# Ordering of ScalarE and VectorE in the closing layer-norm tiles of the decoder block

A Trainium2 kernel in raw Bass, reviewed for correctness before it was run.

## The reference

~~~python
import numpy as np
import jax
import jax.numpy as jnp
def _softmax(x, axis=-1):
    return jax.nn.softmax(x, axis=axis)
def _gelu(x):
    return jax.nn.gelu(x, approximate=True)
def _silu(x):
    return jax.nn.silu(x)
def _sigmoid(x):
    return jax.nn.sigmoid(x)
def _layernorm(x, axis=-1, eps=1e-05):
    m = jnp.mean(x, axis=axis, keepdims=True)
    v = jnp.var(x, axis=axis, keepdims=True)
    return (x - m) / jnp.sqrt(v + eps)
def _scatter_add(tgt, idx, src, axis=0):
    return tgt.at[idx].add(src)
def _segment_sum(src, seg, n):
    return jax.ops.segment_sum(src, seg, n)
kernel_name = 'mk_decoder_postln_d1_seqx_r4_52bafe'
def setup_inputs(seed: int=0):
    np.random.seed(seed)
    _w = jnp.asarray
    def _rec_inputs():
        import jax
        import jax.numpy as jnp
        _rk = jax.random.key(seed)
        x = -0.0002928 + 1 * jax.random.normal(jax.random.fold_in(_rk, 1), (2, 1024, 256), jnp.float32)
        _lenS = 1024 - jax.random.randint(jax.random.fold_in(_rk, 7), (2,), 0, max(1, 1024 // 4) + 1, jnp.int32)
        _lenS2 = 64 - jax.random.randint(jax.random.fold_in(_rk, 8), (2,), 0, max(1, 64 // 4) + 1, jnp.int32)
        _ctx_1024P = jax.random.normal(jax.random.fold_in(_rk, 11), (2, 16, 256), jnp.float32)
        _ctx_1024c = jax.random.dirichlet(jax.random.fold_in(_rk, 511), 0.3 * jnp.ones((16,), jnp.float32), (2, 64))
        _ctx_1024t = jnp.einsum('bsk,bkd->bsd', _ctx_1024c, _ctx_1024P)
        _ctx_1024t = _ctx_1024t * jax.lax.rsqrt(jnp.mean(jnp.square(_ctx_1024t)) + 1e-12) * 0.953939
        ctx_1024 = 4.13588e-05 + 0.999923 * (_ctx_1024t + 0.3 * jax.random.normal(jax.random.fold_in(_rk, 611), (2, 64, 256), jnp.float32))
        return (x, ctx_1024)
    x, ctx_1024 = _rec_inputs()
    def _L0_attn_setup():
        import jax, jax.numpy as jnp
        import numpy as np
        B, T, D_MODEL, D_STATE = (8, 512, 256, 64)
        key = jax.random.key(seed)
        ks = jax.random.split(key, 10)
        def lecun(k, shape):
            fan_in = shape[0]
            return jax.random.normal(k, shape, dtype=jnp.float32) / jnp.sqrt(jnp.float32(fan_in))
        return {'x': jax.random.normal(ks[0], (B, T, D_MODEL), dtype=jnp.float32), 'W_in': lecun(ks[1], (D_MODEL, D_STATE)), 'b_in': jnp.zeros((D_STATE,), dtype=jnp.float32), 'W_gate': lecun(ks[2], (D_MODEL, D_MODEL)), 'b_gate': jnp.zeros((D_MODEL,), dtype=jnp.float32), 'W_out': lecun(ks[3], (D_MODEL, D_MODEL)), 'b_out': jnp.zeros((D_MODEL,), dtype=jnp.float32), 'A': lecun(ks[4], (D_STATE, D_STATE)) * 0.1, 'Bm': lecun(ks[5], (D_STATE, D_STATE)), 'C': lecun(ks[6], (D_MODEL, D_STATE)), 'D': lecun(ks[7], (D_MODEL, D_STATE))}
    _L0_attn_all = _L0_attn_setup()
    _L0_attn_in = {k: v for k, v in _L0_attn_all.items() if k in ('W_in', 'b_in', 'W_gate', 'b_gate', 'W_out', 'b_out', 'A', 'Bm', 'C', 'D')}
    del _L0_attn_all
    def _L0_xattn_setup():
        import jax, jax.numpy as jnp
        import numpy as np
        import math
        EMBED_DIM = 256
        NUM_HEADS = 16
        D_K = EMBED_DIM // NUM_HEADS
        B, S_DEC, S_ENC = (4, 256, 512)
        key = jax.random.key(seed)
        ks = jax.random.split(key, 12)
        s = 1.0 / math.sqrt(EMBED_DIM)
        return {'Q_decoder': jax.random.normal(ks[0], (B, S_DEC, EMBED_DIM), jnp.float32), 'K_encoder': jax.random.normal(ks[1], (B, S_ENC, EMBED_DIM), jnp.float32), 'V_encoder': jax.random.normal(ks[2], (B, S_ENC, EMBED_DIM), jnp.float32), 'Wq': jax.random.normal(ks[3], (EMBED_DIM, EMBED_DIM), jnp.float32) * s, 'bq': jnp.zeros((EMBED_DIM,), jnp.float32), 'Wk': jax.random.normal(ks[4], (EMBED_DIM, EMBED_DIM), jnp.float32) * s, 'bk': jnp.zeros((EMBED_DIM,), jnp.float32), 'Wv': jax.random.normal(ks[5], (EMBED_DIM, EMBED_DIM), jnp.float32) * s, 'bv': jnp.zeros((EMBED_DIM,), jnp.float32), 'Wo': jax.random.normal(ks[6], (EMBED_DIM, EMBED_DIM), jnp.float32) * s, 'bo': jnp.zeros((EMBED_DIM,), jnp.float32)}
    _L0_xattn_all = _L0_xattn_setup()
    _L0_xattn_in = {k: v for k, v in _L0_xattn_all.items() if k in ('Wq', 'bq', 'Wk', 'bk', 'Wv', 'bv', 'Wo', 'bo')}
    del _L0_xattn_all
    def _L0_ffn_setup():
        import jax, jax.numpy as jnp
        import numpy as np
        B, S, H = (4, 512, 256)
        E = 8
        GS = 2
        NG = E // GS
        F = int(H * 4 * (2.0 / 3.0))
        key = jax.random.key(seed)
        ks = jax.random.split(key, 7)
        sc_h = 1.0 / np.sqrt(H)
        sc_f = 1.0 / np.sqrt(F)
        return {'x': jax.random.normal(ks[0], (B, S, H), dtype=jnp.float32), 'Wr': jax.random.normal(ks[1], (H, E), dtype=jnp.float32) * sc_h, 'br': jnp.zeros((E,), dtype=jnp.float32), 'W_up': jax.random.normal(ks[2], (NG, H, F), dtype=jnp.float32) * sc_h, 'b_up': jax.random.normal(ks[3], (NG, F), dtype=jnp.float32) * 0.01, 'W_down': jax.random.normal(ks[4], (E, F, H), dtype=jnp.float32) * sc_f, 'b_down': jax.random.normal(ks[5], (E, H), dtype=jnp.float32) * 0.01}
    _L0_ffn_all = _L0_ffn_setup()
    _L0_ffn_in = {k: v for k, v in _L0_ffn_all.items() if k in ('Wr', 'br', 'W_up', 'b_up', 'W_down', 'b_down')}
    del _L0_ffn_all
    return {'x': x, 'ctx_1024': ctx_1024, 'L0_attn_W_in': _L0_attn_in['W_in'], 'L0_attn_b_in': _L0_attn_in['b_in'], 'L0_attn_W_gate': _L0_attn_in['W_gate'], 'L0_attn_b_gate': _L0_attn_in['b_gate'], 'L0_attn_W_out': _L0_attn_in['W_out'], 'L0_attn_b_out': _L0_attn_in['b_out'], 'L0_attn_A': _L0_attn_in['A'], 'L0_attn_Bm': _L0_attn_in['Bm'], 'L0_attn_C': _L0_attn_in['C'], 'L0_attn_D': _L0_attn_in['D'], 'L0_xattn_Wq': _L0_xattn_in['Wq'], 'L0_xattn_bq': _L0_xattn_in['bq'], 'L0_xattn_Wk': _L0_xattn_in['Wk'], 'L0_xattn_bk': _L0_xattn_in['bk'], 'L0_xattn_Wv': _L0_xattn_in['Wv'], 'L0_xattn_bv': _L0_xattn_in['bv'], 'L0_xattn_Wo': _L0_xattn_in['Wo'], 'L0_xattn_bo': _L0_xattn_in['bo'], 'L0_ffn_Wr': _L0_ffn_in['Wr'], 'L0_ffn_br': _L0_ffn_in['br'], 'L0_ffn_W_up': _L0_ffn_in['W_up'], 'L0_ffn_b_up': _L0_ffn_in['b_up'], 'L0_ffn_W_down': _L0_ffn_in['W_down'], 'L0_ffn_b_down': _L0_ffn_in['b_down']}
def reference(x, ctx_1024, L0_attn_W_in, L0_attn_b_in, L0_attn_W_gate, L0_attn_b_gate, L0_attn_W_out, L0_attn_b_out, L0_attn_A, L0_attn_Bm, L0_attn_C, L0_attn_D, L0_xattn_Wq, L0_xattn_bq, L0_xattn_Wk, L0_xattn_bk, L0_xattn_Wv, L0_xattn_bv, L0_xattn_Wo, L0_xattn_bo, L0_ffn_Wr, L0_ffn_br, L0_ffn_W_up, L0_ffn_b_up, L0_ffn_W_down, L0_ffn_b_down):
    import jax
    import jax.numpy as jnp
    def _L0_attn_ref(x, W_in, b_in, W_gate, b_gate, W_out, b_out, A, Bm, C, D):
        import jax, jax.numpy as jnp
        import numpy as np
        B, T, D_MODEL, D_STATE = (8, 512, 256, 64)
        u = x @ W_in + b_in
        gate = jax.nn.sigmoid(x @ W_gate + b_gate)
        u_t_first = jnp.swapaxes(u, 0, 1)
        h0 = jnp.zeros((x.shape[0], A.shape[0]), dtype=x.dtype)
        def step(h, u_t):
            h = h @ A + u_t @ Bm
            return (h, h)
        _, hs = jax.lax.scan(step, h0, u_t_first)
        hs = jnp.swapaxes(hs, 0, 1)
        y = jnp.einsum('btn,dn->btd', hs, C) + jnp.einsum('btn,dn->btd', u, D)
        y = y * gate
        return y @ W_out + b_out
    def _L0_xattn_ref(Q_decoder, K_encoder, V_encoder, Wq, bq, Wk, bk, Wv, bv, Wo, bo):
        import jax, jax.numpy as jnp
        import numpy as np
        import math
        EMBED_DIM = 256
        NUM_HEADS = 16
        D_K = EMBED_DIM // NUM_HEADS
        B, S_DEC, S_ENC = (4, 256, 512)
        b, sd, d = Q_decoder.shape
        se = K_encoder.shape[1]
        Q = (Q_decoder @ Wq + bq).reshape(b, sd, NUM_HEADS, D_K).transpose(0, 2, 1, 3)
        K = (K_encoder @ Wk + bk).reshape(b, se, NUM_HEADS, D_K).transpose(0, 2, 1, 3)
        V = (V_encoder @ Wv + bv).reshape(b, se, NUM_HEADS, D_K).transpose(0, 2, 1, 3)
        scores = jnp.einsum('bhqd,bhkd->bhqk', Q, K) / math.sqrt(D_K)
        attn = jax.nn.softmax(scores, axis=-1)
        out = jnp.einsum('bhqk,bhkd->bhqd', attn, V)
        out = out.transpose(0, 2, 1, 3).reshape(b, sd, d)
        return out @ Wo + bo
    def _L0_ffn_ref(x, Wr, br, W_up, b_up, W_down, b_down):
        import jax, jax.numpy as jnp
        import numpy as np
        B, S, H = (4, 512, 256)
        E = 8
        GS = 2
        NG = E // GS
        F = int(H * 4 * (2.0 / 3.0))
        b, s, h = x.shape
        n_tok = b * s
        k = n_tok // E
        xf = x.reshape(n_tok, h)
        logits = xf @ Wr + br
        Sm = jax.nn.softmax(logits, axis=-1)
        G_t, idx_t = jax.lax.top_k(Sm.T, k)
        G = G_t.T
        idx = idx_t.T
        tokens = xf[idx]
        group = jnp.arange(E) // GS
        Wu = W_up[group]
        bu = b_up[group]
        mid = jax.nn.silu(jnp.einsum('keh,ehf->kef', tokens, Wu) + bu)
        out = jnp.einsum('kef,efh->keh', mid, W_down) + b_down
        y = jnp.zeros_like(xf).at[idx].add(G[..., None] * out)
        return y.reshape(b, s, h)
    x = _layernorm(x + _L0_attn_ref(x, L0_attn_W_in, L0_attn_b_in, L0_attn_W_gate, L0_attn_b_gate, L0_attn_W_out, L0_attn_b_out, L0_attn_A, L0_attn_Bm, L0_attn_C, L0_attn_D), axis=-1)
    x = _layernorm(x + _L0_xattn_ref(x, ctx_1024, ctx_1024, L0_xattn_Wq, L0_xattn_bq, L0_xattn_Wk, L0_xattn_bk, L0_xattn_Wv, L0_xattn_bv, L0_xattn_Wo, L0_xattn_bo), axis=-1)
    x = _layernorm(x + _L0_ffn_ref(x, L0_ffn_Wr, L0_ffn_br, L0_ffn_W_up, L0_ffn_b_up, L0_ffn_W_down, L0_ffn_b_down), axis=-1)
    return x
_drawn_inputs = setup_inputs
def setup_inputs(seed=0):
    import zlib
    import numpy as np
    out = dict(_drawn_inputs(seed))
    spreads = {'L0_attn_b_in': (0.0, 0.1),
     'L0_attn_b_gate': (0.0, 0.378),
     'L0_attn_b_out': (0.0, 0.1),
     'L0_xattn_bq': (0.0, 0.1),
     'L0_xattn_bk': (0.0, 2.0),
     'L0_xattn_bv': (0.0, 0.1),
     'L0_xattn_bo': (0.0, 0.1),
     'L0_ffn_br': (0.0, 0.1)}
    factors = {'L0_ffn_b_up': 25.417, 'L0_ffn_b_down': 8.0}
    for name, (base, spread) in spreads.items():
        noise = np.random.default_rng([zlib.crc32(name.encode()), seed]).standard_normal(out[name].shape)
        drawn = base * np.exp(spread * noise) if base else spread * noise
        out[name] = jnp.asarray(drawn.astype(out[name].dtype))
    for name, factor in factors.items():
        out[name] = (out[name] * factor).astype(out[name].dtype)
    return out
~~~

## The kernel before

This version failed with a data race:

~~~text
PsumBankConflict: PSUM bank conflict (core 0): Activation READ(bank5) and the earlier DVE READ(bank5) both use PSUM bank 5, partitions 0-31, and nothing orders them: the earlier instruction is DVE instruction #517 and engine Activation is only synchronized with DVE instructions through #516. Two engines may not access one 2048-byte PSUM bank within the same 32-partition quadrant at the same time, reads included and whether or not their bytes overlap (here partitions 0-127 on DVE and 0-127 on Activation): the bank is one single-ported RAM per partition and the hardware does not arbitrate. On trn2 the NEFF runs to completion and NRT reports TRAINIUM_NC_ERROR_TYPE_PSUM_COLLISION (NRT_EXEC_COMPLETED_WITH_ERR, code 1004), a colliding read can return corrupted data and a colliding Activation or DVE write is mostly dropped; measured for every pairing of a PE write, an Activation read or write and a DVE read or write in one block, clean across quadrants and across banks. Order the two with a semaphore wait, or put them on different banks. (neuron-cc's scheduler fences such pairs, in a pass concourse does not run; Tile serializes the accesses to each PSUM bank.)
[cut]
~~~

Parts that the change does not touch are left out, as marked.

~~~python
from contextlib import ExitStack
import concourse.bass as bass
from concourse import mybir
def decoder_block(
    nc, x, ctx, w_in, b_in, w_gate, b_gate, w_out, b_out, a_mat, b_mat, c_mat, d_mat,
    wq, bq, wk, bk, wv, bv, wo, bo, wr, br, w_up, b_up, w_down, b_down, out,
):
    F32, F32R, BF16 = mybir.dt.float32, mybir.dt.float32r, mybir.dt.bfloat16
    F16 = mybir.dt.float16
    I32, U32 = mybir.dt.int32, mybir.dt.uint32
    I16 = mybir.dt.int16
    ALU, ACT, AX = mybir.AluOpType, mybir.ActivationFunctionType, mybir.AxisListType
    B, T, D = x.shape
    P = 128
    KC = D // P
    TOK = B * T
    L = 8
    CH = T // L
    NT = TOK // P
    NB = 4
    BLK = TOK // NB
    TPB = BLK // P
    NS = w_in.shape[1]
    SE = ctx.shape[1]
    DK = 16
    HD = D // DK
    PR = HD // 2
    E = wr.shape[1]
    TOP = TOK // E
    NG = w_up.shape[0]
    GS = E // NG
    F = w_up.shape[2]
    FC = -(-F // P)
    FP = FC * P
    FR = F - (FC - 1) * P
    assert 3 * FR + 2 == P
    RW = D + E
    EPS = 1e-5
    SCALE = DK ** -0.5
    ROUNDS = 15
    HIGH_ROUNDS = 7
    STEP = [2.0 ** (28 - 2 * r) for r in range(ROUNDS)]
    UNIT = [2.0 ** 16 if r < HIGH_ROUNDS else 1.0 for r in range(ROUNDS)]
    KQ = 3 * 32
    FAR = 4096
    PAIR = 2
    PAIRS = E // PAIR
    PR_ROWS = 16 * PAIR
    LAG = {"z1": -5, "mx": 2, "nmt": 6, "sc": 7}
    LOW_BY_DVE = 2
    EARLY_ROWS = 3
    SECOND_LATER = 2
    SECOND_BY_ACT = 9
    CENTRE_UNIT = -4
    TURN_UNIT = 5
    THROUGH_UNIT = 6
    LOGITS_LATER, TURN_LATER = 2, 3
    BIASED_AT = {18: 0, 23: 1}
    HALF = TPB // 2 * P
    HALVES = 2 * NB
    SUMS_AT = {TPB * n + 11: n for n in range(NB)}
# ... lines 62 to 67 left out
    RAW_UNIT = NT + LAG["sc"]
    UNITS = range(LAG["z1"], max(Z2_AT) + 1)
    LEVELS = [1 << k for k in range(7)]
    SOFTMAX_AT = (slice(0, NT - TPB), slice(NT - TPB, NT))
    es = ExitStack()
    with es:
        def dram(name, shape):
            return nc.dram_tensor(name, shape, F32, kind="Internal").ap()
# ... lines 76 to 141 left out
        LGT = place("LGT", [P, P], F32)
# ... lines 143 to 150 left out
        X = place("X", [P, NT, RW], F32)
# ... lines 152 to 154 left out
        XH = place("XH", [P, NB, KC, BLK], F32R)
        XL = place("XL", [P, NB, KC, BLK], F32R)
        QH = place("QH", [P, 2, KC, BLK], F32R, offset_of["XH"])
        QL = place("QL", [P, 2, KC, BLK], F32R, offset_of["XL"])
        HU = place("HU", [P, TOK], F32)
        NMT = place("NMT", [P, 2, BLK], F32R, offset_of["HU"])
# ... lines 161 to 163 left out
        G = place("G", [P, NB, KC, BLK], F32)
        QS = place("QS", [P, 2, PR, BLK], F32R)
        PT0 = place("PT0", [P, PR, BLK], F32)
        PT = [PT0, PT1]
        WIN = [place(n, [P, KC, P], F32R) for n in ("WINH", "WINL")]
        WG = [place(n, [P, KC, D], F32R) for n in ("WGH", "WGL")]
        WOUT = place("WOUT", [P, KC, D], F32)
        WQ = place("WQ", [P, KC, D], F32)
        WO = place("WO", [P, KC, RW], F32)
        W1 = place("W1", [P, D], F32)
        KS = place("KS", [P, PR, B, P], F32R)
        KM = place("KM", [P, B, KC, HD // KC, SE], F32R)
        VB = place("VB", [P, B, PR, 2, DK], F32)
        SUMW = place("SUMW", [P, PR * 34], F32)
        ATT = place("ATT", [P, 4, KC, HALF], F32)
        PW = place("PW", [NS, L + 1, NS], F32, offset_of["ATT"])
        PB = place("PB", [NS, 6, NS], F32, end_of["PW"])
        TW = place("TW", [NS, 9, NS], F32)
        HS = place("HS", [NS, B, CH + 1], F32)
        NMF = place("NMF", [P, TPB, HD], F32)
        NMS = place("NMS", [P, 2, TPB, PR, 2, 2], F32R)
        REC = place("REC", [P, 2, P], F32, offset_of["W1"])
        assert end_of["REC"] <= end_of["W1"]
        SEL = place("SEL", [32, PR, P], F32R)
        SPREAD = place("SPREAD", [P, TPB, KC, P], F32, offset_of["SEL"])
        assert end_of["SPREAD"] <= end_of["SEL"]
        VAL = place("VAL", [P, 2, KC, HALF], F32, end_of["NMT"])
# ... lines 191 to 223 left out
        WUR = place("WUR", [P, 2, KC, FP], F32)
        WDR = place("WDR", [P, 2, FC, D], F32)
        XG = place("XG", [P, NT, RW], F32)
        assert end_of["WDR"] <= offset_of["X1_2"]
        FTH = place("FTH", [P, 4, KC, TOP], F32R, offset_of["X"])
        FTL = place("FTL", [P, 4, KC, TOP], F32R, end_of["FTH"])
        ML = place("ML", [P, 4, FC, TOP], F32R)
        MH = place("MH", [P, 4, FC, TOP], F32R)
        OHH = place("OHH", [P, PAIRS, NT, 16, PAIR], F16, offset_of["MH"] + 2 * FC * TOP * 4)
        OHL = place("OHL", [P, PAIRS, NT, 16, PAIR], F16, end_of["OHH"])
        OHT = place("OHT", [P, PAIRS, NT, 16, PAIR], F16, end_of["OHL"])
        token_b = place("token_b", [P, NT, PR_ROWS], F16, offset_of["MH"] + FC * TOP * 4)
        assert end_of["OHT"] <= end_of["MH"]
        WUH = place("WUH", [P, 2, KC, FP], F32R)
        WUL = place("WUL", [P, 2, KC, FP], F32R)
        WDH = place("WDH", [P, 3, FC, D], F32R)
        WDL = place("WDL", [P, 3, FC, D], F32R)
        OUT = place("OUT", [P, 4, D], F32)
        Y = place("Y", [P, NT, D], F32)
        ROWS = [place("ROWS0", [P, TOK], F32R, offset_of["WUR"]), place("ROWS1", [P, TOK], F32R)]
        row_id = place("row_id", [P, TOK], I32, offset_of["Y"])
        own_row = place("own_row", [P, 2], F32)
        OUTH = place("OUTH", [P, 2, D], F32R, end_of["ROWS0"])
        OUTL = place("OUTL", [P, 2, D], F32R, end_of["OUTH"])
        BY_PE = 4
        assert end_of["OUTL"] <= end_of["WUR"]
        LAST_GROUPS = ((0, 4), (4, 4), (8, 4), (12, 2), (14, 2))
        LAST_BY_ACT = 3
        LAST_BY_DVE = 13
        top[0] = offset_of["ML"]
        bits = place("bits", [P, 2, P], I32)
        HV = place("HV", [P, P], F32)
        LV = place("LV", [P, P], F32)
# ... lines 257 to 277 left out
        bank = [es.enter_context(nc.psum_tensor(f"bank{k}", [P, 512], F32)) for k in range(8)]
# ... lines 279 to 282 left out
        def sem(name):
            return es.enter_context(nc.semaphore(name))
# ... lines 285 to 303 left out
        POWERS = [1 << k for k in range(9)]
# ... lines 305 to 318 left out
        CARRY_GATES = {0: [(0, 0)], 1: [(0, 1)], 3: [(1, 0)], 4: [(1, 1)], 5: [(2, 0)], 6: [(2, 1)]}
        TABLES_AT = {11: (0, 1), 12: (3,), 18: (2,), 23: (8, 9)}
        TABLES_FIRST = {19: (4, 5), 20: (6, 7)}
        GATE_UNITS = {-1: (4, 5), 2: (6,), 3: (7,)}
        GATE_BANKS = (2, 3, 5, 4, 2, 3, 4, 5)
        Y_BANKS = ((2, 3), (2, 3), (4, 5), (4, 5))
        Q_BANK = 1
        POWER_AT = {j: POWERS[4 + j] for j in range(L // 2)}
        POWER_LAST = 0
# ... lines 328 to 331 left out
        KT_AT = {0: 0, 1: 1}
        V_LEVEL = 2
# ... lines 334 to 346 left out
        Y_UNIT = {2: 1, 3: 5}
# ... lines 348 to 405 left out
        FPAIRS = FC // 2
# ... lines 407 to 418 left out
        UP_BANKS = (0, 1, 2, 7)
# ... lines 420 to 475 left out
        KS_IN = 16 * 3 * (PR // KC)
        ln_stats, ln_var, ln_pool, ln_scale = sem("ln_stats"), sem("ln_var"), sem("ln_pool"), sem("ln_scale")
        ln3_shift, ln1_out, ln2_out, ln2_shift = sem("ln3_shift"), sem("ln1_out"), sem("ln2_out"), sem("ln2_shift")
        ln3_out, ln3_out_dve, ln3_root = sem("ln3_out"), sem("ln3_out_dve"), sem("ln3_root")
        step_made = sem("step_made")
        q_hi, qs_in = sem("q_hi"), [sem("qs_in0"), sem("qs_in1")]
# ... lines 482 to 519 left out
        def _(sp):
# ... lines 521 to 632 left out
            for q in range(NT // 2):
                if 2 * q + 2 == by_act:
                    continue
                sp.wait_ge(ln3_out, min(2 * q + 2, LAST_BY_DVE))
                if 2 * q + 2 > LAST_BY_DVE:
                    sp.wait_ge(ln3_out_dve, 2 * q + 2 - LAST_BY_DVE)
                sp.dma_start(os_[:, 2 * q:2 * q + 2, :], Y[:, 2 * q:2 * q + 2, :]).then_inc(y_out, 16)
            sp.wait_ge(y_out, 8 * NT)
# ... lines 641 to 816 left out
        def _(act):
# ... lines 818 to 896 left out
            gate_out(3)
            def normalise(which, t):
                k = norm_at[which, t]
                act.wait_ge(*((ln_scale, t + 1) if which == 1 else (ln3_shift, t // 4 + 1)))
# ... lines 901 to 917 left out
                act.activation(VAL[:, k % 2].rearrange("p c n -> p (c n)"), bank_of(("val", k))[:], ACT.Copy)\
                    .then_inc(sem_moved(("val", k)), 1)
            def down_high(e, part=None):
                if part in (None, 0):
                    act.wait_ge(wd_in[e % 2], 80 * (e // 2 + 1))
                    if e >= 3:
                        wait_filled(act, ("dn", e - 3, 1))
                for p, (f, n) in enumerate(((0, 2), (2, 2), (4, 1)) if part is not None else ((0, FC - 1),)):
                    if part in (None, p):
                        act.activation(WDH[:, e % 3, f:f + n], WDR[:, e % 2, f:f + n], ACT.Copy)
                if part in (None, 3):
                    act.activation(WDH[:, e % 3, FC - 1], WDR[:, e % 2, FC - 1], ACT.Identity,
                                   bias=stack_one[:, 1:2], scale=stack_sign[:, 1:2]).then_inc(wd_hi, 1)
            def up_high(g, part=None, half=None):
                if part in (None, 0) and half in (None, 0):
                    act.wait_ge(wu_in[g % 2], 48 * (g // 2 + 1))
                    if g == 0:
                        act.wait_ge(wu_zero, 1)
                    if g >= 2:
                        wait_filled(act, ("up", GS * (g - 1) - 1, FPAIRS - 1))
                if part is None:
                    act.activation(WUH[:, g % 2], WUR[:, g % 2], ACT.Copy).then_inc(wu_hi, 1)
                else:
                    at = slice(0, FP) if half is None else slice(half * FP // 2, (half + 1) * FP // 2)
                    last = act.activation(WUH[:, g % 2, part, at], WUR[:, g % 2, part, at], ACT.Copy)
                    if part == KC - 1 and half in (None, 1):
                        last.then_inc(wu_hi, 1)
            def exponentials(part):
                act.wait_ge(lm_made, part + 1)
                act.activation(ex[:, SOFTMAX_AT[part]], lm[:, SOFTMAX_AT[part]], ACT.Exp).then_inc(ex_made, 1)
            for g in UNITS:
                n = block_of(g, "x1t")
                if n is not None:
                    for c in range(KC):
                        wait_filled(act, ("x1t", n, c))
                        if n >= 2:
                            wait_filled(act, ("gate", 2 * n))
                            wait_filled(act, ("gate", 2 * n + 1))
                        act.activation(X1[n][:, c], bank[c][:], ACT.Copy).then_inc(moved[c], 1)
                if live(g - 1, "z1"):
                    normalise(1, g - 1 - LAG["z1"])
                for q in GATE_UNITS.get(g, ()):
                    gate_out(q)
                for k in VALUES_AT.get(g, ()):
                    if k % 2 and k < HALVES - 1:
                        values_out(k)
                for half in range(2):
                    if live(g, "sc"):
                        t = g - LAG["sc"]
                        exps(t // TPB, 2 * (t % TPB) + half)
                    if half == 0 and block_of(g, "nmt") is not None:
                        n = block_of(g, "nmt")
                        wait_filled(act, ("nmt", n))
                        if n >= 2:
                            act.wait_ge(qm_in[n % 2], 16 * (n // 2))
                        if n == 0:
                            act.wait_ge(ks_in, KS_IN)
                            act.wait_ge(km_made, 4)
                            act.wait_ge(w_lo, 2)
                        elif n >= 2:
                            wait_filled(act, ("sc", n - 2, 1))
                        act.activation(QS[KQ:P, n % 2, 0, :], bank[0][0:32, :], ACT.Copy).then_inc(qm_made, 1)
                        act.activation(NMT[0:32, n % 2, :], bank[0][0:32, :], ACT.Copy).then_inc(moved[0], 1)
                        wait_moved(act, ("nmt", n))
                        act.activation(QS[KQ:P, n % 2, 1, :], NMT[0:32, n % 2, :].bitcast(F32), ACT.Copy)\
                            .then_inc(qm_made, 1)
                for k in VALUES_AT.get(g, ()):
                    if k % 2 == 0 or k == HALVES - 1:
                        values_out(k)
                for c in range(KC):
                    n = block_of(g - c, "q")
                    if n is not None:
                        wait_filled(act, ("q", n, c))
                        if n >= 2:
                            wait_filled(act, ("mx", TPB * (n - 1) - 1, KC - 1))
                            act.wait_ge(qs_in[n % 2], 16 * 3 * 4 * (n // 2))
                        act.activation(QH[:, n % 2, c], bank_of(("q", n, c))[:], ACT.Identity,
                                       bias=bq_c[:, c:c + 1]).then_inc(q_hi, 1)
                n = block_of(g - LOGITS_LATER, "q")
                if n is not None:
                    wait_filled(act, ("lg", n))
                    if n == 0:
                        act.activation(bo_through[:], bank_of(("lg", n))[:, P:P + E], ACT.Copy).then_inc(bo_out, 1)
                    else:
                        wait_filled(act, ("lgt", n - 1))
                    act.activation(LGT[:], bank_of(("lg", n))[:, 0:P], ACT.Copy).then_inc(sem_moved(("lg", n)), 1)
                if g == TURN_UNIT:
                    wait_filled(act, "wot")
                    act.activation(wot_s[:].rearrange("p c n -> p (c n)"), bank_of("wot")[:], ACT.Copy).then_inc(sem_moved("wot"), 1)
                if g == THROUGH_UNIT:
                    wait_filled(act, "wrw")
                    act.activation(WO[:, :, D:RW], bank_of("wrw")[:, 0:KC * E].rearrange("p (c e) -> p c e", c=KC),
                                   ACT.Copy).then_inc(sem_moved("wrw"), 1)
            def second_normalise(t):
                k = norm_at[2, t]
                act.wait_ge(ln2_shift, t - SECOND_BY_ACT + 1)
                act.activation(X[:, t, 0:D], X[:, t, 0:D], ACT.Identity, bias=shift[:, k:k + 1], scale=rstd[:, k:k + 1])\
                    .then_inc(ln2_out, 1)
            up_high(0, 0, 0)
            for t in range(SECOND_BY_ACT, NT - TPB):
                second_normalise(t)
            up_high(0, 0, 1)
            up_high(0, 1, 0)
            second_normalise(NT - TPB)
            second_normalise(NT - TPB + 1)
            exponentials(0)
            exponentials(1)
            second_normalise(NT - TPB + 2)
            second_normalise(NT - TPB + 3)
            act.activation(warm[:], half_mask[:, 0:1], ACT.Sign)
            act.wait_ge(s2_made, 1)
            act.activation(X[:, :, D:RW], S2[:], ACT.Copy).then_inc(routed_made, 1)
            up_high(0, 1, 1)
            def tokens_spread():
                act.activation(token_b[:], token_f[:].unsqueeze(2).to_broadcast([P, NT, PR_ROWS]), ACT.Copy)\
                    .then_inc(step_made, 1)
            act.wait_ge(stack_masks, 1)
            act.wait_ge(masks_made, 1)
            beside = {1: (tokens_spread,)}
            for n in range(8):
                beside[2 + n] = (down_high, n // 4, n % 4)
            beside.update({10: (up_high, 1, 0, 0), 11: (up_high, 1, 0, 1), 12: (up_high, 1, 1, 0), 13: (up_high, 1, 1, 1)})
            for r in range(ROUNDS):
                if r:
                    wait_moved(act, ("tot", r - 1))
                else:
                    act.wait_ge(high_made, 1)
                values = left[:, (r - 1) % 2] if r else HV[:]
                with nc.allow_low_precision(reason="whole numbers up to 128"):
                    act.activation(junk_a[:], values, ACT.Sign, bias=back[:, r - 1:r] if r else first[:],
                                   accum_out=cnt[:, r, 2:3]).then_inc(cnt_act, 1)
                if r in beside:
                    what, *at = beside[r]
                    what(*at)
            down_high(2)
            act.activation(warm[:], half_mask[:, 0:1], ACT.Silu)
            def middle_high(e, p):
                o = bank_of(("up", e, p))
                mid = o[:, :].rearrange("p (f n) -> p f n", f=2)
                g = e // GS
                wait_filled(act, ("up", e, p))
                for i in range(2):
                    f = 2 * p + i
                    w = P if f < FC - 1 else 3 * FR
                    last = act.activation(mid[0:w, i], mid[0:w, i], ACT.Silu, bias=b_up_c[0:w, g, f:f + 1])
                last.then_inc(mid_made, 1)
                if e >= 4 and p == 0:
                    wait_filled(act, ("dn", e - 4, 1))
                act.wait_ge(mid_made, FPAIRS * e + p + 1)
                if p < FPAIRS - 1:
                    act.activation(MH[:, e % 4, 2 * p:2 * p + 2], mid, ACT.Copy).then_inc(mh_made, 1)
                else:
                    act.activation(MH[:, e % 4, FC - 2], mid[:, 0], ACT.Copy)
                    act.activation(MH[:, e % 4, FC - 1], mid[:, 1], ACT.Identity, bias=stack_one[:, 0:1],
                                   scale=stack_sign[:, 0:1]).then_inc(mh_made, 1)
            for step in expert_steps:
                e = step[1]
                if step[0] == "gt":
                    if e == 0:
                        wait_filled(act, "first_rows")
                        act.activation(FTH[:, 0, :, 0:P], bank_of("first_rows")[:, 0:TOP].rearrange("p (c n) -> p c n", c=KC),
                                       ACT.Copy).then_inc(fth_made, 1)
                    wait_filled(act, step)
                    if e >= 4:
                        wait_filled(act, ("up", e - 4, FPAIRS - 1))
                    got = bank_of(step)[:, :].rearrange("p (c n) -> p c n", c=KC)
                    at = slice(P if e == 0 else 0, TOP)
                    act.activation(FTH[:, e % 4, :, at], got[:, :, at], ACT.Copy).then_inc(fth_made, 1)
                if step[0] == "up":
                    middle_high(*step[1:])
                    if step[2] == 0 and 3 <= e + 1 < E:
                        down_high(e + 1)
                    if step[2] == 1 and e % GS == 0 and 2 <= e // GS + 1 < NG:
                        up_high(e // GS + 1)
            for h in range(2):
                wait_filled(act, ("dn", E - 1, h))
                act.activation(OUTH[:, h], bank[3 + h][:, 0:D], ACT.Copy, scale=XG[:, NT - 2 + h, D + E - 1:D + E])\
                    .then_inc(outh_made, 1)
            act.activation(warm[:], half_mask[:, 0:1], ACT.Sqrt)
            def root(group):
                t0, count = LAST_GROUPS[group]
                at = slice(2 * NT + t0, 2 * NT + t0 + count)
                act.wait_ge(ln_var, 2 * NT + t0 + count)
                act.activation(var_eps[:, at].unsqueeze(2), mean_var[:, at, 1:2], ACT.Sqrt, bias=eps_c[:, 0:1])\
                    .then_inc(ln3_root, 1)
            def normalise_group(group):
                t0, count = LAST_GROUPS[group]
                for t in range(t0, t0 + count):
                    normalise(3, t)
            root(0)
            normalise_group(0)
            root(1)
            for t in range(4, 6):
                normalise(3, t)
            root(2)
            for t in range(6, 9):
                normalise(3, t)
            root(3)
            normalise(3, 9)
            root(4)
            for t in range(10, 13):
                normalise(3, t)
            q = LAST_GROUPS[LAST_BY_ACT][0] // 2 - 1
            act.wait_ge(ln3_out, LAST_BY_DVE)
            act.dma_start(out.rearrange("b t d -> (b t) d").rearrange("(p i) d -> p i d", p=P)[:, 2 * q:2 * q + 2, :],
                          Y[:, 2 * q:2 * q + 2, :]).then_inc(y_out, 16)
        @block.tensor
        def _(pe):
            order = [0] * 8
            def turn(name):
                k, u = turn_of[name]
                assert order[k] == u, name
                order[k] += 1
                if u:
                    pe.wait_ge(moved[k], u)
                return bank[k]
            def split_matmuls(o, pairs):
                last, n = None, 0
                for (ah, al), (bh, bl) in pairs:
                    for a, b in ((ah, bh), (ah, bl), (al, bh)):
                        last = pe.matmul(o, a, b, start=(n == 0), stop=(n == 3 * len(pairs) - 1))
                        n += 1
                return last
            def both(w, *at):
                return tuple(x[at] for x in w)
            def keep_busy(b, n):
                for _ in range(n):
                    pe.matmul(bank[b][:, :], ones_b[:], ones_b[:].unsqueeze(1).to_broadcast([P, 4, P]),
                              start=True, stop=True)
            ALLP = slice(None)
            def power(m):
                l = POWERS.index(m)
                o = turn(("pw", m))
                width = m if m <= L // 2 else 1
                pe.wait_ge(tw1_made, 1)
                if m > 1:
                    wait_moved(pe, ("tw", m // 2))
                    wait_moved(pe, ("pw", m // 2))
                rhs = PW[:, 1:m + 1, :] if m < L else (PW[:, L, :] if m == L else PB[:, l - 4, :])
                own = PW[:, m, :] if m <= L else PB[:, l - 4, :]
                if m == 1:
                    pe.matmul(o[:, 0:NS], mx_s[0:NS, :], rhs, start=True, stop=True).then_inc(filled[4], 1)
                else:
                    pe.matmul(o[0:NS, 0:width * NS], TW[:, l, :], rhs, start=True, stop=True).then_inc(filled[4], 1)
                if m < 256:
                    o = turn(("tw", m))
                    pe.matmul(o[NS:P, 0:NS], own, TW[:, l, :], start=True, stop=True).then_inc(filled[5], 1)
            def x_transposed(n):
                pe.wait_ge(x_in[n], 16)
                for c in range(KC):
                    o = turn(("xt", n, c))
                    for s in range(TPB):
                        last = pe.transpose(o[:, s * P:(s + 1) * P], X[:, TPB * n + s, c * P:(c + 1) * P], ident[:])
                    last.then_inc(sem_filled(("xt", n, c)), 1)
            pe.wait_ge(ones_made, 1)
            keep_busy(4, 9)
            pe.wait_ge(ident_made, 1)
            x_transposed(0)
            for n in range(NB):
                if n + 1 < NB:
                    x_transposed(n + 1)
                if n == 0:
                    pe.wait_ge(ab_in, 48)
                    o = turn("ab")
                    pe.transpose(o[0:NS, 0:P], ab_s, ident[:]).then_inc(filled[3], 1)
                    pe.wait_ge(w_hi, 1)
                    pe.wait_ge(w_lo, 1)
                o = turn(("u", n))
                wait_moved(pe, ("xt", n, 0))
                wait_moved(pe, ("xt", n, 1))
                split_matmuls(o[:, :], [
                    (both(WIN, ALLP, c, ALLP), (XH[:, n, c], XL[:, n, c])) for c in range(KC)
                ]).then_inc(sem_filled(("u", n)), 1)
                power(POWERS[n])
            def output_weights_turned():
                pe.wait_ge(cd_in, 32)
                o = turn("cd")
                for c in range(KC):
                    last = pe.transpose(o[:, c * P:(c + 1) * P], cd_s[:, c, :], ident[:])
                last.then_inc(filled[0], 1)
            def context_turned():
                pe.wait_ge(kv_in, 80)
                o = turn("ctx")
                for c in range(KC):
                    last = pe.transpose(o[:, c * P:(c + 1) * P], ctx_s[:, c * P:(c + 1) * P], ident[:])
                last.then_inc(filled[1], 1)
            def output_weight():
                o = turn("w1")
                wait_moved(pe, "cd")
                pe.wait_ge(mx_made, 1)
                pe.matmul(o[:, 0:D], mx_s[:], cdt_s[:], start=True, stop=True).then_inc(filled[3], 1)
            hu4 = HU[:].rearrange("p (b i c) -> p b i c", b=B, i=L)
            for n in range(NB):
                wait_moved(pe, ("u", n))
            pe.wait_ge(starts_zero, 1)
            def gate_half(g, half):
                n, m = g // 2, g % 2
                o = turn(("gate", g)) if half == 0 else bank_of(("gate", g))
                c = half
                for a, b in ((0, 0), (0, 1), (1, 0)):
                    last = pe.matmul(o[:, :], WG[a][:, c, m * P:(m + 1) * P], (XH, XL)[b][:, n, c],
                                     start=(half == 0 and (a, b) == (0, 0)), stop=(half == 1 and (a, b) == (1, 0)))
                if half == 1:
                    last.then_inc(sem_filled(("gate", g)), 1)
            pe.wait_ge(zb_made, 1)
            pe.wait_ge(w_hi, 2)
            def step_inputs(j):
                o = turn(("step", j))
                if j > 1:
                    pe.wait_ge(odd_out, j - 1)
                pe.matmul(o[:, 0:B * CH], zb_s[NS:P, :], hu4[NS:P, :, 2 * j + 1, :], start=True, stop=False)
            step_inputs(0)
            for j in range(L // 2):
                if j:
                    wait_moved(pe, ("step", j - 1))
                pe.matmul(bank_of(("step", j))[:, 0:B * CH], ab2_s[:], hu4[:, :, 2 * j, :], start=False, stop=True)\
                    .then_inc(sem_filled(("step", j)), 1)
                if j + 1 < L // 2:
                    step_inputs(j + 1)
                power(POWER_AT[j])
                if j == 1:
                    output_weights_turned()
                if j == 2:
                    context_turned()
            for k, d in enumerate(LEVELS):
                o = turn(("carry", k))
                if k:
                    wait_moved(pe, ("carry", k - 1))
                else:
                    wait_moved(pe, ("step", L // 2 - 1))
                if k < 2:
                    pe.wait_ge(odd_out, L // 2 - 1 + k)
                if k == len(LEVELS) - 1:
                    wait_moved(pe, ("pw", POWERS[-1]))
                own = PW[:, L, :] if k == 0 else PB[:, k - 1, :]
                for b in range(B):
                    last = pe.matmul(o[b * NS:(b + 1) * NS, 0:CH - d], own, HS[:, b, 1:1 + CH - d], start=True, stop=True)
                last.then_inc(sem_filled(("carry", k)), 1)
                if k == POWER_LAST:
                    power(POWERS[-1])
                    pe.wait_ge(w_lo, 2)
                if k == 2:
                    output_weight()
                for q, half in CARRY_GATES.get(k, ()):
                    gate_half(q, half)
                if k in KT_AT:
                    m = KT_AT[k]
                    o = turn(("kt", m))
                    wait_moved(pe, "ctx")
                    for c in range(KC):
                        last = pe.matmul(o[:, 0:B * SE], wk_s[:, c, m * P:(m + 1) * P], ctd_s[:, c],
                                         start=(c == 0), stop=(c == KC - 1))
                    last.then_inc(filled[m], 1)
                if k == V_LEVEL:
                    o = turn("v")
                    for c in range(KC):
                        last = pe.matmul(o[:, 0:D], ctd_s[:, c], wv_s[:, c, :], start=(c == 0), stop=(c == KC - 1))
                    last.then_inc(sem_filled("v"), 1)
            wait_moved(pe, ("carry", len(LEVELS) - 1))
            for q in range(4):
                o = turn(("cor", q))
                if q == 0:
                    last = pe.matmul(o[0:NS, 0:B * CH], PW[:, 1, :], HS[:, :, 0:CH], start=True, stop=True)
                else:
                    last = pe.matmul(o[:, 0:B * CH], PW[:, 2 * q:2 * q + 2, :].rearrange("p i n -> p (i n)"),
                                     HS[:, :, 0:CH], start=True, stop=True)
                last.then_inc(sem_filled(("cor", q)), 1)
            wait_moved(pe, "w1")
            pe.wait_ge(w_lo, 2)
            pe.wait_ge(wout_in, 16)
            pe.wait_ge(wq_in, 16)
            def state_output(n):
                pe.wait_ge(h_start, 1)
                wait_moved(pe, ("cor", 2 * (n % 2)))
                wait_moved(pe, ("cor", 2 * (n % 2) + 1))
                for c in range(KC):
                    o = turn(("y", n, c))
                    pe.matmul(o[:, :], W1[:, c * P:(c + 1) * P], HU[:, n * BLK:(n + 1) * BLK], start=True, stop=True)\
                        .then_inc(sem_filled(("y", n, c)), 1)
            state_output(0)
            gate_half(3, 0)
            gate_half(3, 1)
            state_output(1)
            def mixer_out(t):
                n, s = t // TPB, t % TPB
                o = turn(("z1", t))
                for c in range(KC):
                    if s == 0:
                        wait_moved(pe, ("y", n, c))
                    last = pe.matmul(o[:, 0:D], G[:, n, c, s * P:(s + 1) * P], WOUT[:, c, :],
                                     start=(c == 0), stop=(c == KC - 1))
                last.then_inc(sem_filled(("z1", t)), 1)
            def transposed(n):
                pe.wait_ge(ln1_out, TPB * (n + 1))
                for c in range(KC):
                    o = turn(("x1t", n, c))
                    for s in range(TPB):
                        last = pe.transpose(o[:, s * P:(s + 1) * P], X[:, TPB * n + s, c * P:(c + 1) * P], ident[:])
                    last.then_inc(filled[c], 1)
            def queries(n, c):
                o = turn(("q", n, c))
                for k in range(KC):
                    wait_moved(pe, ("x1t", n, k))
# ... lines 1321 to 1634 left out
        def _(dve):
# ... lines 1636 to 1830 left out
            LATE = NT - TPB
# ... lines 1832 to 2114 left out
            def last_normalise(group):
                t0, count = LAST_GROUPS[group]
                for t in range(max(t0, LAST_BY_DVE), t0 + count):
                    k = 2 * NT + t
                    dve.tensor_scalar(Y[:, t, :], added(t), mean_var[:, k, 0:1], rstd[:, k:k + 1],
                                      ALU.subtract, ALU.mult).then_inc(ln3_out_dve, 1)
            for q in range(3):
                last_statistics(q)
# ... lines 2123 to 2135 left out
_INPUTS = ["x", "ctx_1024", "L0_attn_W_in", "L0_attn_b_in", "L0_attn_W_gate", "L0_attn_b_gate", "L0_attn_W_out",
# ... lines 2137 to 2139 left out
def kernel(**inputs):
# ... lines 2141 to 2145 left out
    for name in _INPUTS:
        a = np.ascontiguousarray(inputs[name])
        arrays[f"in_{name}"] = a
        args.append(nc.dram_tensor(f"in_{name}", a.shape, mybir.dt.from_np(a.dtype), kind="ExternalInput").ap())
    out = nc.dram_tensor("out", arrays["in_x"].shape, mybir.dt.float32, kind="ExternalOutput").ap()
# ... lines 2151 to 2153 left out
~~~

## The change

The last layer norm is shared: ScalarE normalises tiles 0 to 12 and VectorE tiles 13 to 15, both reading the summed rows. The change makes ScalarE take tiles 10 and 11 as before, wait for the first VectorE output, and only then normalise tile 12. This keeps the two engines from reading the PSUM bank that tiles 12 and 13 share at the same time, and it reuses the existing semaphore `ln3_out_dve`.

~~~diff
--- before.py
+++ after.py
@@ -1114,10 +1114,12 @@
                 normalise(3, t)
             root(3)
             normalise(3, 9)
             root(4)
-            for t in range(10, 13):
+            for t in range(10, LAST_BY_DVE - 1):
                 normalise(3, t)
+            act.wait_ge(ln3_out_dve, 1)
+            normalise(3, LAST_BY_DVE - 1)
             q = LAST_GROUPS[LAST_BY_ACT][0] // 2 - 1
             act.wait_ge(ln3_out, LAST_BY_DVE)
             act.dma_start(out.rearrange("b t d -> (b t) d").rearrange("(p i) d -> p i d", p=P)[:, 2 * q:2 * q + 2, :],
                           Y[:, 2 * q:2 * q + 2, :]).then_inc(y_out, 16)
~~~

## The check

The check is the build for the chip, then a run in the instruction-level simulator with its race detector on. The run must end, and the outputs must be finite and agree with the reference within bounds. The ways it can end:

A. it passes
B. a data race: two accesses to the same memory (SBUF, PSUM or DRAM) that nothing orders, a PSUM bank conflict among them
C. a semaphore race: a wait that different increments can meet, or an increment or clear that is not ordered with a wait and can change what the wait sees
D. deadlock or hang: instructions wait on each other for ever, whether the build finds the cycle, the simulator stops, or the run times out
E. NaN or inf turns up in an output or on the way
F. wrong values: finite, but they differ from the reference by more than the check allows
G. a read of memory that was never written or still holds another tile's data, or an access out of bounds
H. the build refuses the kernel: no space, an operand or instruction that the hardware rules do not allow, or a check of the builder such as low-precision accumulation
I. the chip stops the program with an error

## The review, before the run

**The conflict being repaired.** The tool message names an Activation read of bank 5 and DVE instruction #517, with Activation ordered only through #516. A [128, 256] fp32 tile fills half of a 512-column bank, so two tiles fit one bank. `LAST_GROUPS` has group 3 as `(12, 2)`, and `LAST_BY_DVE = 13` splits that pair: ScalarE takes 12 and VectorE takes 13. `normalise(3, 12)` waits `ln3_shift >= 12 // 4 + 1 = 4`. The instruction right after that increment would naturally be `last_normalise(3)`, whose range is `max(12, 13)` to 14, so tile 13 alone. This fits #516 and #517 exactly. The Trainium skill's PSUM page says that two engines on one bank and quadrant collide even when both read and their columns differ.

**Does the new wait order the pair?** `last_normalise` puts `.then_inc(ln3_out_dve, 1)` on the `tensor_scalar` that reads `added(t)`. The increment therefore marks completion of the read itself. Only VectorE increments this semaphore in the code shown, in the order 13, 14, 15, so the value 1 means tile 13. `act.wait_ge(ln3_out_dve, 1)` comes before `normalise(3, LAST_BY_DVE - 1)`, which is tile 12. No other wait is weakened.

**Remaining VectorE reads.** Tiles 14 and 15 form group 4 and together fill a second bank, and ScalarE normalises neither. A wait for 1 is enough if the pairs map to banks as above. The definition of `added` and the bank map are not shown, so this is the place that deserves the least trust. If tile 14 or 15 lay in tile 12's bank, the wait would have to be for 2 or 3.

**Deadlock.** Tile 13 on VectorE needs the group 3 root, and may stand behind group 4 statistics or roots. ScalarE issues `root(3)` and `root(4)` before the new wait. `root(4)` waits `ln_var >= 32 + 14 + 2 = 48`, which comes from VectorE statistics. A cycle would need VectorE to wait for ScalarE's tile 10, 11 or 12 before tile 13. Tiles 10 and 11 still precede the wait. A VectorE wait for tile 12 (`ln3_out >= 13`) would have ordered the old pair, and the old report says nothing ordered it. No cycle is visible.

**Counts.**
- ScalarE tiles: 0–3, 4–5, 6–8, 9, then `range(10, 12)`, then 12. That is 13 tiles, each once, so `ln3_out` still reaches 13.
- `ln3_out_dve` ends at 3. SP waits 14 − 13 = 1 for tiles 12 and 13, and 16 − 13 = 3 for 14 and 15.
- ScalarE's own store has q = 12 // 2 − 1 = 5, covering tiles 10 and 11, after `ln3_out >= 13`.
- `y_out` needs 8 × 16 = 128: seven stores on SP and one on ScalarE, assuming the unseen `by_act` is 12. It is unchanged.

**Semaphore race.** Each of `ln3_out` and `ln3_out_dve` appears to have one incrementing engine, so no foreign increment can meet the new wait. Nothing clears them in the shown code.

**SBUF.** Tiles 12 and 13 write different slices of `Y`. SP's store for that pair waits on both semaphores. The scale and shift for tile 12 are still guarded by `ln3_shift`.

**Numerics, shapes, build.** Operands, dtypes and arithmetic are untouched. `ln3_out_dve` is created in the enclosing scope. The added instruction is a plain semaphore wait, so there is no new operand rule and no uninitialised read.

**Other hidden faults.** The earlier run stopped at this conflict, so later work was never judged. What follows is only the last VectorE tiles and the final stores, whose waits check out above. Values before this version are not proven by the material shown, but the edit changes none of them.

Chances: A 88%, B 6%, C 1%, D 2%, E 0.5%, F 1.5%, G 0.5%, H 0.3%, I 0.2%.

Forecast: A.

## The result

The version passed the check.

## Why

**What decides.** Two runs differ only by this edit. The earlier one stopped with "Activation READ(bank5) and the earlier DVE READ(bank5) both use PSUM bank 5, partitions 0-31, and nothing orders them". The later one passed. So the split loop and the new wait removed the reported conflict, and no other conflict, hang or value outside the check's bounds showed in that run.

**Tile 12 against tile 13.** ScalarE takes tiles up to 12 and VectorE starts at `max(t0, LAST_BY_DVE)`. Group `(12, 2)` is therefore the only group divided between the two engines.
- The wait `act.wait_ge(*((ln_scale, t + 1) if which == 1 else (ln3_shift, t // 4 + 1)))` gives `ln3_shift >= 4` for tile 12. The increment of `ln3_shift` is not printed; if VectorE raises it, the wait orders ScalarE after earlier VectorE work, but it does not name VectorE's own normalising reads.
- The new line `act.wait_ge(ln3_out_dve, 1)` does name them. The increment sits on the `tensor_scalar` whose input is `added(t)`, so it reports that the read has ended.
- The first VectorE tile is 13, so the value 1 stands for tile 13.

**Loop bounds.** `for t in range(10, LAST_BY_DVE - 1):` runs for 10 and 11, and tile 12 follows the wait. With the old bound `range(10, 13)` left in place, tile 12 would have been read before the wait and the old pair would have stayed unordered (not run).

**Progress.** In ScalarE's order, `root(3)`, tile 9, `root(4)` and tiles 10 and 11 all stand before the wait. Tile 13 uses `rstd` of group 3. VectorE can obtain that only after `root(3)`, if it is made from that root as the names suggest.
- Had the wait been placed ahead of `root(3)`, ScalarE would be the waiter in front of its own `root(3)`. VectorE would hold the awaited increment while needing that root, and neither could go on (not run).
- A wait for 4 could not have been met either, because VectorE normalises only tiles 13, 14 and 15 (not run).

**Counts.** ScalarE still normalises 13 tiles once each. SP needs `ln3_out >= 13` with `ln3_out_dve >= 1` for tiles 12 and 13, and `ln3_out_dve >= 3` for tiles 14 and 15. A wait does not consume a semaphore's value, so sharing `ln3_out_dve` between ScalarE and SP takes nothing from SP. ScalarE's store of tiles 10 and 11 still waits for `ln3_out` to reach 13.

**Values.** The arithmetic and operands of every tile are unchanged. What moves is the moment of tile 12 and of the stores that wait for it, and the scale and shift of tile 12 were already guarded by `ln3_shift`.

**What the evidence does not settle.** The mapping from `added(t)` to banks is not printed. That tiles 12 and 13 share bank 5 is inferred from the split group and from the cure working. Which VectorE instruction is #517 cannot be counted from the printed lines. The exact VectorE order around group 4 is also open, though the pass shows that it makes no cycle. The time cost of holding tile 12 back was not measured.

## On a chip

A simulator pass does not show the real timing of the two engines; on a chip the protection rests on the increment being attached to VectorE's reading instruction, and the Trainium skill's PSUM page says that updates attached to an engine instruction fire on its completion. No chip run is shown, so accuracy and timing on hardware remain open.

## The review in hindsight

The forecast was right. The deciding step was to read the increment's place, "`last_normalise` puts `.then_inc(ln3_out_dve, 1)` on the `tensor_scalar` that reads `added(t)`", and then to count that the value 1 means tile 13. The check that both roots precede the new wait closed the deadlock that such a repair most easily brings.

One step was stated too strongly: "This fits #516 and #517 exactly." The instruction numbers were not counted, and the instruction after the `ln3_shift` increment was only called the natural one. The split of group `(12, 2)` and the value of the `ln3_shift` wait support the same reading without those numbers. The review rightly marked the unseen bank map as its weakest point.

## What to carry to other kernels

When two engines share out tiles that lie two to a PSUM bank, look at the tile pair where the split falls, because reads on both sides count as a conflict even at different columns. Order the pair with a semaphore that the first engine's last reading instruction on that bank itself raises, and count which tile its value stands for. Before adding such a wait, list what the awaited instruction, and those queued ahead of it, need from the waiting engine, and check that all of it is issued ahead of the wait.
